# A change to a kernel

A Trainium2 kernel in raw Bass. Each change is traced through the code before it is run; then its result is given, and at the end why.

## The inputs

The reference program's inputs, by name, type and shape:

~~~text
x: float32 [6250, 256]
src: int32 [100000]
dst: int32 [100000]
edge_weight: float32 [100000]
L0_mix_Wqkv: float32 [768, 256]
L0_mix_bqkv: float32 [768]
L0_mix_Wproj: float32 [256, 256]
L0_mix_bproj: float32 [256]
L0_mix_temperature: float32 [1, 8, 1, 1]
L0_ffn_gate_w: float32 [256, 16]
L0_ffn_gate_b: float32 [16]
L0_ffn_w1: float32 [16, 256, 512]
L0_ffn_b1: float32 [16, 512]
L0_ffn_w2: float32 [16, 512, 256]
L0_ffn_b2: float32 [16, 256]
L0_ffn_gamma: float32 [256]
L0_ffn_beta: float32 [256]
~~~

## The kernel

This version passes the check below. Parts that the changes do not touch are left out, as marked.

~~~python
from contextlib import ExitStack
import concourse.bass as bass
from concourse import mybir
ALU = mybir.AluOpType
ACT = mybir.ActivationFunctionType
AX = mybir.AxisListType
F32 = mybir.dt.float32
I32 = mybir.dt.int32
BF16 = mybir.dt.bfloat16
U32 = mybir.dt.uint32
P = 128
N = 6250
E = 100000
C = 256
H, D = 8, 32
X = 16
F = 512
FC = F // P
NT = 50
NP = NT * P
EB = 8
GB = 12
NBK = 49
CT = 16
NCH = 49
ET = NCH * CT
assert ET * P >= E and NBK * P >= N
NB = 112
NRB = NB * EB // 64
assert NB * EB * P >= E + NBK * (2 * P - 1) and NRB * 64 == NB * EB
DUMMY = 1024 * P
SPREAD = (N - P) // (P - 1)
assert SPREAD * (P - 1) + P - 1 < N
CW = CT * P + P
WID = NBK * CT
TG = 112
NTG = WID // TG
assert TG * NTG == WID and TG % CT == 0
BEND = [7, 14, 21, 28, 35, 42, 47, 49]
OHA = 6
CAP = (ET + 4) * P
LW = DUMMY + NBK * CAP
BIG = 16384
DW = 48
VK = 3 * D + 1
LG = 2 * D + 1
NK = NBK
QB = 4
NQB = (NK + QB - 1) // QB
SKIP = 6
KE = 4
KP = (NK - SKIP) * KE
EP = 440
PER = 11
assert EP % 2 == 0 and 2 * EP <= NB * EB and 2 * EP * P >= E + NBK * (2 * P - 1)
SCALE = float(D) ** 0.25
EPS_N = 1e-12
EPS_LN = 1e-5
U = 5
NU = NT // U
R = NP + P
ZW = C + 4
FT = 113
FTL = FT + 4
assert FT >= (2 * NK * P + X * (P - 1)) // P and FT % 4 == 1
ZR = X * R + 20 * P
def unit_tiles(u):
    return min(U, NK - u * U)
def width(b):
    return min(QB, NK - QB * b)
def batch_of(c):
    return sum(c >= end for end in BEND)
def first_edge(z):
    if z >= 2 * NQB:
        return EP
    if z >= 2 * (NQB - 1):
        left = EP - KP - 2 * PER * (NQB - 1)
        return EP - left + (z % 2) * (left // 2)
    return KP + PER * z
def pair_order():
    order = [("edge", e) for e in range(KP)]
    for z in range(2 * NQB):
        mine = [("edge", e) for e in range(first_edge(z), first_edge(z + 1))]
        if z and z % 2 == 0:
            mine.insert(0, ("proj", QB * (z // 2 - 1)))
            mine.insert(2, ("proj", QB * (z // 2 - 1) + 2))
        order += mine
    order.append(("proj", NK - 1))
    return {what: i for i, what in enumerate(order)}
ORDER = pair_order()
PAIRS = len(ORDER)
def program(nc, x, srcT, dstT, wT, wqkvT, bqkv, wprojT, bproj, temp, gate_w, gate_b, w1, b1T, w2, b2,
            gamma, beta, out):
    with ExitStack() as ctx:
        def sb(name, shape, dt=F32):
            return ctx.enter_context(nc.sbuf_tensor(name, shape, dt))
        def sem(name):
            return ctx.enter_context(nc.semaphore(name))
        def sems(name, n):
            return [sem(f"{name}{i}") for i in range(n)]
        ds = bass.ds
        def window(t, offset, dims):
            a = t
            return bass.AP(tensor=a.tensor, offset=a.offset + offset, ap=[list(a.ap[0])] + dims)
        xn_dram = nc.dram_tensor("xn_dram", [NK * P, C], F32).ap()
        rec_dram = nc.dram_tensor("rec_dram", [2 * LW, 1], I32).ap()
        sort_dram = nc.dram_tensor("sort_dram", [NCH * 2 * CW, 1], I32).ap()
        bkt_dram = nc.dram_tensor("bkt_dram", [NRB, 64], I32).ap()
        z_dram = nc.dram_tensor("z_dram", [ZR, ZW], F32).ap()
        sum_dram = [nc.dram_tensor(f"sum_dram{k}", [NP + P, C], F32).ap() for k in range(2)]
# ... lines 111 to 137 left out
        big = sb("big", [P, 2 * X * 1024])
# ... lines 139 to 172 left out
        qkvb = part([P, 2 * C])
# ... lines 174 to 176 left out
        rn = part([P, 2 * H])
# ... lines 178 to 208 left out
        rows = big[:, ROW0:].rearrange("p (t c) -> p t c", t=NK)
# ... lines 210 to 341 left out
        bank = [ctx.enter_context(nc.psum_tensor(f"bank{k}", [P, 512], F32)) for k in range(4)]
        bqk = ctx.enter_context(nc.psum_tensor("bqk", [P, 1024], F32))
        b67 = ctx.enter_context(nc.psum_tensor("b67", [P, 1024], F32))
# ... lines 345 to 402 left out
        s_dve = sem("s_dve")
# ... lines 404 to 407 left out
        s_xnst = sem("s_xnst")
# ... lines 409 to 420 left out
        s_qr = sem("s_qr")
# ... lines 422 to 454 left out
        ZST = [16 * len(range(k, NU, 3)) for k in range(3)]
        ZSC = [sum(32 * unit_tiles(u) for u in range(k, NU, 3)) for k in range(3)]
# ... lines 457 to 483 left out
        NCONST = 30
        NCLOAD = 16 * 9
        ADDS = [0]
# ... lines 487 to 490 left out
        def _(sp):
            def load_x(i, k):
                u = 2 * i + k
                sp.dma_start(acc[:, ds(u * U, U), :],
                             x[ds(u * U * P, U * P), :].rearrange("(u p) c -> p u c", p=P)).then_inc(s_xin[k], 16)
            sp.dma_start(srcI, srcT).then_inc(s_etab, 16)
            sp.dma_start(dstI, dstT).then_inc(s_etab, 16)
# ... lines 498 to 512 left out
            sp.dma_start(z_dram[X * R:, :].rearrange("(r p) c -> p r c", p=P),
                         pad0.unsqueeze(1).broadcast_to([P, 20, ZW])).then_inc(s_pz, 16)
            def store_sorted(c):
                sp.wait_ge(s_foldS, c + 1)
                sp.dma_start(sort_dram[c * 2 * CW:(c + 1) * 2 * CW, :].rearrange("(w r) o -> w (r o)", w=2)[:, 0:CT * P]
                             .rearrange("w (c s) -> w c s", c=CT),
                             permC[c % 2][0:32, :].bitcast(I32)).then_inc(s_sort[c % 2], 16)
            def store_xn(u):
                sp.wait_ge(s_xn, u + 1)
                n = min(U, NK - u * U)
                sp.dma_start(xn_dram[u * U * P:(u * U + n) * P, :].rearrange("(u p) c -> p u c", p=P),
                             rows[:, u * U:u * U + n, :]).then_inc(s_xnst, 16)
            for c in range(NCH):
                if 0 < c < NU // 2:
# ... lines 527 to 536 left out
            def load_w(m, e):
                if m == 1:
                    sp.dma_start(w1s[:, e], w1[e].rearrange("(c p) f -> p c f", p=P)).then_inc(s_w, 16)
                else:
                    sp.dma_start(w2s[:, e], w2[e].rearrange("(c p) f -> p c f", p=P)).then_inc(s_w, 16)
# ... lines 542 to 556 left out
            with sp.Fori(0, X // 2) as e:
                row = sp.value_load(tailI[0:1, ds(e, 1)], min_val=0, max_val=X * R - P)
                sp.dma_start(z_dram[ds(row, P), :], padrow).then_inc(s_tail, 16)
            for k in range(3):
                sp.wait_ge(s_zsc[k], ZSC[k])
# ... lines 562 to 564 left out
            def load_z(t, k):
                row = sp.value_load(rowI[0:1, ds(t, 1)], min_val=0, max_val=ZR - P)
                sp.dma_start(zt[k], z_dram[ds(row, P), :]).then_inc(s_ztin[k], 16)
            def load_b2(t, k):
                ex = sp.value_load(expI[0:1, ds(t, 1)], min_val=0, max_val=X - 1)
                sp.dma_start(b2t[k], bass.AP(tensor=b2.tensor, offset=b2.offset + ex * C, ap=[[0, P], [1, C]])).then_inc(s_b2in[k], 16)
# ... lines 571 to 602 left out
        def _(pool):
            n = [0]
            def done(ins):
                n[0] += 1
                ins.then_inc(s_const, 1)
            def masked(t, pattern, op, base, cm, fill, also=None):
                pool.wait_ge(s_const, n[0])
                done(pool.affine_select(out=t, in_=t, pattern=pattern, compare_op=op, fill=fill, base=base,
                                        channel_multiplier=cm))
# ... lines 612 to 650 left out
            for m, end in enumerate(BEND):
# ... lines 652 to 660 left out
                if m == 0:
                    pool.wait_ge(s_bpe, 1)
                    pool.wait_ge(s_xn, NU)
                    for u in range(NU):
                        mine = acc[:, u * U:(u + 1) * U, :]
                        pool.tensor_tensor(mine, mine, bprojE.unsqueeze(1).broadcast_to([P, U, C]), ALU.add).then_inc(s_accb, 1)
                for c in range(first, end):
                    pool.wait_ge(s_win[c - first], 16 * (m + 1))
# ... lines 669 to 688 left out
            pool.wait_ge(s_bktst, 16)
            pool.wait_ge(s_xnst, 16 * NU)
            for t in range(2 * EP):
                if t >= GB:
# ... lines 693 to 696 left out
            def scatter_z(u, k):
                pool.wait_ge(s_idxz, u + 1)
                pool.sem_inc(s_here, 1)
                for j in range(unit_tiles(u)):
                    for m in range(2):
                        pool.indirect_dma_start(out=z_dram, in_=zt5[k][:, j, :], in_offset=None,
                                                out_offset=bass.IndirectOffsetOnAxis(ap=idxz[k][:, j, m:m + 1], axis=0)
                                                ).then_inc(s_zsc[k], 16)
# ... lines 705 to 715 left out
            for t in range(FT):
# ... lines 717 to 722 left out
                if 4 <= t < 4 + NK:
                    mine = acc[:, t - 4, :]
                    pool.tensor_tensor(mine, mine, beta_b[:], ALU.add).then_inc(s_xb, 1)
            pool.wait_ge(s_gb, 32)
            for u in range(NU):
                pool.wait_ge(s_fn, u + 1)
                n = unit_tiles(u)
                pool.tensor_tensor(zc[u][:, 0:n, :], zc[u][:, 0:n, :], gamma_b.unsqueeze(1).broadcast_to([P, n, C]), ALU.mult).then_inc(s_gm, 1)
        @block.scalar
        def _(act):
# ... lines 733 to 744 left out
            def answer(q, out_, in_, func, **kw):
                act.wait_ge(s_ask, q + 1)
                act.activation(out_, in_, func, **kw).then_inc(s_act, 1)
            NORM_ASKS = 2 * NU
            def unit_root(u, q):
                answer(q, std5[:], mv[:, ds(u * U, U), 1:2].rearrange("p u o -> p (u o)"), ACT.Sqrt, bias=eps[:])
            def norm_rows(u):
                act.wait_ge(s_ask, 2 * u + 2)
                for j in range(min(U, NK - u * U)):
                    t = u * U + j
                    row = rows[:, ds(t, 1), :].rearrange("p o c -> p (o c)")
                    a = act.activation(row, acc[:, ds(t, 1), :].rearrange("p o c -> p (o c)"), ACT.Identity, scale=rstd[:, ds(t, 1)], bias=nbias[:, ds(t, 1)])
                a.then_inc(s_xn, 1)
            act.wait_ge(s_const, NCONST)
            act.wait_ge(s_cload, NCLOAD)
            def sort_totals(c):
                act.wait_ge(s_tt, c + 1)
                if c >= 2:
                    act.wait_ge(s_tot, c - 1)
                act.activation(ttS[c % 2][0:TG, 0:NTG], ps_tt, ACT.Copy).then_inc(s_ttS, 1)
            def sort_table(c):
                m = batch_of(c)
                act.wait_ge(s_tot, c + 1)
                if m >= 2:
                    act.wait_ge(s_idxs, m - 1)
                act.activation(ntab[m % 2][:, c - (BEND[m - 1] if m else 0), :], ps_tot, ACT.Copy).then_inc(s_totS, 1)
            def sort_perm(c):
                act.wait_ge(s_perm, c + 1)
                if c >= 2:
                    act.wait_ge(s_fold, c - 1)
                act.activation(perm4[c % 2], ps_perm, ACT.Copy).then_inc(s_perm4, 1)
            def sort_fold(c):
                act.wait_ge(s_fold, c + 1)
                if c >= 2:
                    act.wait_ge(s_sort[c % 2], 16 * (c // 2))
                act.activation(permC[c % 2][0:32, :], ps_fold, ACT.Copy).then_inc(s_foldS, 1)
            def sort_slots(c):
                act.wait_ge(s_pk, c + 1)
                if c >= 2:
                    act.wait_ge(s_perm, c - 1)
                for t in range(OHA):
                    act.activation(ohs[c % 2][:, t, :], iotaP, ACT.Square, scale=-1.0, bias=pkF[c % 2][:, 1, t:t + 1]
                                   ).then_inc(s_oha0, 1)
                act.wait_ge(s_oha0, OHA * (c + 1))
                mine = ohs[c % 2][:, 0:OHA, :]
                act.activation(mine, mine, ACT.Relu, scale=-1.0, bias=ones[:, 0:1]).then_inc(s_oha, 1)
            sort_totals(0)
            sort_table(0)
# ... lines 793 to 808 left out
            def offsets(q):
                if 4 * q < 2 * EP:
                    if 4 * q >= 2 * EB:
                        act.wait_ge(s_pair, ORDER["edge", 2 * q - EB + 1] + 1)
                    act.wait_ge(s_recs, NRB)
                    for t in range(4 * q, 4 * q + 4):
                        act.activation(wd[t % (2 * EB)], iotaP, ACT.Square, scale=-1.0, bias=locA[:, t:t + 1]).then_inc(s_off, 1)
            def evac_xT(s, k):
                act.wait_ge(s_xTp, s + 1)
                act.activation(xT[k], ps_xT.rearrange("p (c n) -> p c n", c=2), ACT.Copy).then_inc(s_xT, 1)
            def key_turn(s):
                k = s % 2
                if s >= SKIP:
                    offsets(2 * (s - SKIP) + 2)
                act.wait_ge(s_bias, s + 2)
                if s >= 2:
                    act.wait_ge(s_acc, s - 1)
                act.activation(vk[k][:, :, 0:D], bqk[:, 2 * C:3 * C].rearrange("p (h d) -> p h d", h=H), ACT.Copy).then_inc(s_vb, 1)
                act.activation(sq, qkvb, ACT.Square).then_inc(s_sq, 1)
                answer(NORM_ASKS + s, nrm, ss, ACT.Sqrt)
                if s < NK - 1:
                    evac_xT(s + 1, 1 - k)
                if s >= SKIP:
                    offsets(2 * (s - SKIP) + 3)
                act.wait_ge(s_kd, s + 1)
                act.activation(vk[k][:, :, D:2 * D], kd[k][:, :, 0:D], ACT.Copy)
                act.activation(vk[k][:, :, 2 * D + 1:VK], kd[k][:, :, 0:D], ACT.Square).then_inc(s_kx, 1)
            act.wait_ge(s_pz, 16)
            evac_xT(0, 0)
            for s in range(NK):
                if s == SKIP:
                    offsets(0)
                    offsets(1)
                key_turn(s)
            def turn_q(z):
                n = P * width(z // 2)
                act.wait_ge(s_qT, z + 1)
                if z >= 2:
                    act.wait_ge(s_ym, 16 * (z - 1))
                    act.wait_ge(s_t, z - 1)
                act.activation(qT[z % 2][:, 0:n], ps_X[:, 0:n], ACT.Copy)
                act.activation(sqq[z % 2][:, 0:n], ps_X[:, 0:n], ACT.Square).then_inc(s_qTc, 1)
            def query_half(z):
                n = P * width(z // 2)
                mine = [e // 2 + 2 for e in range(first_edge(z), first_edge(z + 1)) if e % 2 == 0]
                for g in range(4):
                    for q in mine[g:g + 1]:
                        offsets(q)
                    for h in range(4):
                        m = 16 * z + 4 * g + h
                        act.wait_ge(s_sel, m + 1)
                        if m >= 8:
                            act.wait_ge(s_ym, m - 7)
                        act.activation(feat[g % 2][h][:, 0:n], bank[h][:, 0:n], ACT.Square).then_inc(s_feat, 1)
                    if g == 2 and z < 2 * NQB - 1:
                        turn_q(z + 1)
                for q in mine[4:]:
                    offsets(q)
            turn_q(0)
            for z in range(2 * NQB):
                query_half(z)
            def gate_root(u):
                act.wait_ge(s_gst, u + 1)
                n = unit_tiles(u)
                act.activation(std5[:, 0:n], mv[:, u * U:u * U + n, 1:2].rearrange("p u o -> p (u o)"), ACT.Sqrt, bias=eps[:]
                               ).then_inc(s_grt, 1)
            def gate_z(u):
                k = u % 3
                act.wait_ge(s_gsc, u + 1)
                if u >= 3:
                    act.wait_ge(s_zst[k], 16 * (u // 3))
                    act.wait_ge(s_zsc[k], 32 * U * (u // 3))
                for j in range(unit_tiles(u)):
                    t = u * U + j
                    act.activation(zt5[k][:, j, 0:C], acc[:, t, :], ACT.Identity, scale=rstd[:, t:t + 1], bias=nbias[:, t:t + 1]
                                   ).then_inc(s_z, 1)
            def gate_exp(u):
                act.wait_ge(s_df, u + 1)
                n = unit_tiles(u)
                act.activation(ew[:, 0:n], df[:, 0:n], ACT.Exp).then_inc(s_ew, 1)
            def gate_turn(u):
                for j in range(unit_tiles(u)):
                    g = (U * (u % 2) + j) % 2
                    act.wait_ge(s_zTp, u * U + j + 1)
                    act.activation(zT[g], ps_zT[g].rearrange("p (c n) -> p c n", c=2), ACT.Copy).then_inc(s_zT, 1)
            for u in range(NU):
                gate_root(u)
# ... lines 896 to 902 left out
            with act.Fori(X // 2, X) as e:
                row = act.value_load(tailI[0:1, ds(e, 1)], min_val=0, max_val=X * R - P)
                act.dma_start(z_dram[ds(row, P), :], padrow).then_inc(s_tail, 16)
            def evac_zT(t, k):
                act.wait_ge(f_zT, t + 1)
                act.activation(zT[k % 2], ps_zT[k % 2].rearrange("p (c n) -> p c n", c=2), ACT.Copy).then_inc(f_zTe, 1)
            def weigh(t, k):
                act.wait_ge(f_yo, t + 3)
                act.wait_ge(f_meta, t + 1)
                act.activation(yo[k], yo[k], ACT.Copy, scale=wslot[k][:]).then_inc(f_ys, 1)
            def expert(t, k, more=True):
                ex = act.value_load(expI[0:1, ds(t, 1)], min_val=0, max_val=X - 1)
                act.wait_ge(f_hT, t + 1)
                for c in range(FC):
                    a = act.activation(hT[k % 2][:, c, :], ps_hT[k % 2][:, c * P:(c + 1) * P], ACT.Relu,
                                       bias=b1c[:, ds(ex * FC + c, 1)])
                a.then_inc(f_hTe, 1)
                if more:
                    evac_zT(t + 2, k)
# ... lines 922 to 935 left out
            def combine_root(u):
                act.wait_ge(s_cst, u + 1)
                n = unit_tiles(u)
                act.activation(std5[:, 0:n], mv[:, u * U:u * U + n, 1:2].rearrange("p u o -> p (u o)"), ACT.Sqrt, bias=eps[:]
                               ).then_inc(s_crt, 1)
            def combine_rows(u):
                act.wait_ge(s_csc, u + 1)
                for j in range(unit_tiles(u)):
                    t = u * U + j
                    a = act.activation(zc[u][:, j, :], zc[u][:, j, :], ACT.Identity, scale=rstd[:, t:t + 1], bias=nbias[:, t:t + 1])
                a.then_inc(s_fn, 1)
            for u in range(NU):
# ... lines 948 to 950 left out
        def _(v):
            n = [0]
            base = [0]
            def mark(ins):
                n[0] += 1
                ins.then_inc(s_dve, 1)
                return base[0] + n[0]
            def need(k):
                v.wait_ge(s_dve, k)
            def join():
                v.wait_ge(s_dve, base[0] + n[0])
            def link(ins):
                mark(ins)
                join()
            def loop(first, last, body):
                start = base[0] + n[0]
                per = body_steps[body]
                with v.Fori(first, last) as i:
                    base[0], n[0] = start + (i - first) * per, 0
                    body(i, False)
                    assert n[0] == per, n[0]
                base[0], n[0] = start + (last - first) * per, 0
            def flat(a):
                return a.rearrange("p o c -> p (o c)")
            def tile(t):
                return flat(acc[:, ds(t, 1), :])
            v.sem_inc(s_bias, 1)
            v.sem_inc(f_yo, 2)
            def row_stats(row, mv_of, n=U):
                for j in range(n):
                    mark(v.bn_stats(st[:, j, :], row(j)))
                join()
                v.sem_inc(s_here, 1)
                for j in range(n):
                    mark(v.bn_aggr(mv5[:, j, :], st[:, j, :]))
                join()
                link(v.tensor_copy(mv_of, mv5[:, 0:n, :]))
            def row_scales(mean, r, b, q):
                v.wait_ge(s_act, q + 1)
                link(v.reciprocal(r, std5[:]))
                link(v.scalar_tensor_tensor(out=b, in0=mean, scalar=-1.0, in1=r, op0=ALU.mult, op1=ALU.mult))
            def unit_scales(u, q):
                cols = ds(u * U, U)
                row_scales(mv[:, cols, 0:1].rearrange("p u o -> p (u o)"), rstd[:, cols], nbias[:, cols], q)
                v.sem_inc(s_ask, 1)
            def norm_stats(u, i, k):
                v.wait_ge(s_xin[k], 16 * (i + 1))
                row_stats(lambda j: tile(u * U + j), mv[:, ds(u * U, U), :])
            def norm_step(u):
                if 0 < u <= NU:
                    unit_scales(u - 1, u - 1)
                if u < NU:
                    norm_stats(u, u // 2, u % 2)
                    v.sem_inc(s_ask, 1)
            def count(c):
                k = c % 2
                if c >= 2:
                    v.wait_ge(s_rank, c - 1)
                v.tensor_tensor(Bm[k], bktB[:, c * CT:(c + 1) * CT].unsqueeze(1).broadcast_to([P, NBK, CT]), iotaB,
                                ALU.is_equal).then_inc(s_B, 1)
            def places(m):
# ... lines 1012 to 1018 left out
                N_ = ntab[k][:, 0:w, 0:NBK]
                S_ = ntab[k][:, 0:w, NBK:2 * NBK]
# ... lines 1021 to 1065 left out
            def sort_chunk(c):
                k = c % 2
                sl = slice(c * CT, (c + 1) * CT)
                v.wait_ge(s_rank, c + 1)
                v.tensor_reduce(rawI, ps_rank[k].rearrange("p (b t) -> p t b", t=CT), AX.X, ALU.max).then_inc(s_pos, 1)
# ... lines 1071 to 1080 left out
                if c >= 2:
                    v.wait_ge(s_perm, c - 1)
                at = mark(v.tensor_tensor(hit, iotaC.unsqueeze(1).broadcast_to([P, CT, CT]),
                                          pkF[k][:, 0, :].unsqueeze(2).broadcast_to([P, CT, CT]), ALU.is_equal))
                mark(v.tensor_tensor(ohs[k][:, OHA:CT, :], iotaP.unsqueeze(1).broadcast_to([P, CT - OHA, P]),
                                     pkF[k][:, 1, OHA:CT].unsqueeze(2).broadcast_to([P, CT - OHA, P]), ALU.is_equal))
                need(at)
                mark(v.tensor_tensor(lw[k][:, :, 0, :], hit, packed[:, sl].unsqueeze(2).broadcast_to([P, CT, CT]), ALU.mult))
                mark(v.tensor_tensor(lw[k][:, :, 1, :], hit, wE[:, sl].unsqueeze(2).broadcast_to([P, CT, CT]), ALU.mult))
                if c <= NU:
                    norm_step(c)
# ... lines 1092 to 1147 left out
            def sort_finish():
# ... lines 1149 to 1157 left out
                link(v.tensor_tensor(fbeg, fend, fncolI, ALU.subtract))
                mark(v.scalar_tensor_tensor(out=fsel, in0=bbase, scalar=1.0 / P, in1=fbeg, op0=ALU.mult, op1=ALU.subtract))
                join()
                mark(v.tensor_scalar(fsel, fsel, -128.0, None, ALU.add))
                wide = [P, NRB, NBK]
                v.wait_ge(s_perm, NCH)
                mark(v.tensor_tensor(sel13, fend.unsqueeze(1).broadcast_to(wide), colj.unsqueeze(2).broadcast_to(wide), ALU.is_gt))
                mark(v.tensor_tensor(sel13b, fbeg.unsqueeze(1).broadcast_to(wide), colj.unsqueeze(2).broadcast_to(wide), ALU.is_gt))
                join()
                mark(v.tensor_reduce(bk13, sel13, AX.X, ALU.add))
                link(v.tensor_tensor(sel13b, sel13, sel13b, ALU.subtract))
                link(v.tensor_tensor(sel13b, sel13b, fsel.unsqueeze(1).broadcast_to(wide), ALU.mult))
                link(v.tensor_reduce(row13, sel13b, AX.X, ALU.add))
                v.tensor_tensor(idxr[:], row13, rowj, ALU.add).then_inc(s_idxr, 1)
                v.tensor_scalar(bk13I[:], bk13, -1.0, float(NBK), ALU.mult, ALU.add).then_inc(s_bkt, 1)
            def unpack():
                for g in range(NRB):
                    cols = slice(64 * g, 64 * (g + 1))
                    v.wait_ge(s_rect, g + 1)
                    mark(v.tensor_copy(wA[:, cols], ps_rec[g % 2][:, 64:P]))
                    link(v.tensor_copy(rpk[:, 0, :], ps_rec[g % 2][:, 0:64]))
                    mark(v.tensor_scalar(dstA[:, cols], rpk[:, 0, :], 7, None, ALU.arith_shift_right))
                    link(v.tensor_scalar(rpk[:, 1, :], rpk[:, 0, :], 127, None, ALU.bitwise_and))
                    v.tensor_copy(locA[:, cols], rpk[:, 1, :]).then_inc(s_recs, 1)
            def qrow(t):
                return flat(rows[:, ds(t, 1), :])
            def weights(q):
                if 4 * q < 2 * EP:
                    mine = wdA[:, 4 * q % (2 * EB):4 * q % (2 * EB) + 4, :]
                    v.wait_ge(s_off, 4 * (q + 1))
                    v.scalar_tensor_tensor(out=mine, in0=mine, scalar=0.0,
                                           in1=wA[:, 4 * q:4 * q + 4].unsqueeze(2).broadcast_to([P, 4, P]),
                                           op0=ALU.is_equal, op1=ALU.mult).then_inc(s_d, 1)
            def collect_edge(t):
                p = ORDER["edge", t // 2]
                bk = v.value_load(tileB[0:1, t:t + 1], min_val=0, max_val=NT - 1)
                mine = flat(acc[:, ds(bk, 1), :])
                v.wait_ge(s_pair, p + 1)
                v.wait_ge(s_add, ADDS[p])
                v.tensor_tensor(mine, mine, ps_pair[p % 2][:, 0:C], ALU.add).then_inc(s_add, 1)
            def collect_proj(i):
                p = ORDER["proj", i]
                v.wait_ge(s_pair, p + 1)
                for j in range(min(2, NK - i)):
                    v.wait_ge(s_add, ADDS[p] + j)
                    v.tensor_tensor(tile(i + j), tile(i + j), ps_pair[p % 2][:, C * j:C * (j + 1)], ALU.add).then_inc(s_add, 1)
            def edge(e):
                if e % 2 == 0:
                    weights(e // 2 + 2)
                collect_edge(2 * e)
            def shifted(k, h):
                return v.tensor_tensor(kk[k][:, h], window(kd[k], h * DW, [[0, 16], [1, D]]),
                                       window(kd[k], h * DW + 1, [[1, 16], [1, D]]), ALU.mult)
            def key_turn(s):
                k = s % 2
                e = KE * (s - SKIP)
                def edges(a, b):
                    if s >= SKIP:
                        for i in range(a, b):
                            edge(e + i)
                v.wait_ge(s_qkv, s + 1)
                if s:
                    v.wait_ge(s_kk, s)
                    v.wait_ge(s_sq, s)
                v.tensor_tensor(qkvb, bqk[:, 0:2 * C], bqkv_b, ALU.add).then_inc(s_bias, 1)
                if s >= SKIP:
                    weights(e // 2 + 2)
                v.wait_ge(s_sq, s + 1)
                link(v.tensor_reduce(ss, sq.rearrange("p (g d) -> p g d", d=D), AX.X, ALU.add))
                link(v.scalar_tensor_tensor(out=ss, in0=ss, scalar=1e-30, in1=ssc, op0=ALU.max, op1=ALU.mult))
                v.sem_inc(s_ask, 1)
                if s >= SKIP:
                    collect_edge(2 * e)
                v.wait_ge(s_act, NU + s + 1)
                link(v.tensor_scalar(nrm, nrm, EPS_N, None, ALU.max))
                link(v.reciprocal(rn, nrm))
                link(v.tensor_tensor(rn, rn, fac, ALU.mult))
                if s == NK - 1:
                    link(v.tensor_scalar(rn[:, H:2 * H], rn[:, H:2 * H], vmask, None, ALU.mult))
                qh = qkvb[:, 0:C].rearrange("p (h d) -> p h d", h=H)
                kh = qkvb[:, C:2 * C].rearrange("p (h d) -> p h d", h=H)
                rq = rn[:, 0:H].unsqueeze(2)
                rk_ = rn[:, H:2 * H].unsqueeze(2)
                if s >= 2:
                    v.wait_ge(s_acc, s - 1)
                    v.wait_ge(s_kx, s - 1)
                mark(v.tensor_tensor(kd[k][:, :, 0:D], kh, rk_.broadcast_to([P, H, D]), ALU.mult))
                mark(v.tensor_tensor(kd[k][:, :, D:DW], kh[:, :, 0:16], rk_.broadcast_to([P, H, 16]), ALU.mult))
                if s == 0:
                    v.wait_ge(s_xnst, 16 * NU)
                v.tensor_tensor(qrow(s).rearrange("p (h d) -> p h d", h=H), qh, rq.broadcast_to([P, H, D]), ALU.mult
                                ).then_inc(s_qr, 1)
                join()
                v.sem_inc(s_kd, 1)
                for h in range(3):
                    shifted(k, h)
                edges(1, 2)
                for h in range(3, 6):
                    shifted(k, h)
                edges(2, 3)
                shifted(k, 6)
                shifted(k, 7).then_inc(s_kk, 1)
                edges(3, KE)
            def finish_moments():
                v.wait_ge(s_acc, NK)
                for a in range(2):
                    mark(v.tensor_scalar(fin[a], bank[a][:], 0.5, None, ALU.mult))
                mark(v.tensor_copy(ling, bank[2][:, 0:H // 2 * LG]))
                join()
                for a in range(2):
                    mark(v.tensor_scalar(fin[a][:, 480:512], fin[a][:, 480:512], 0.5, None, ALU.mult))
                join()
                v.sem_inc(s_fin, 1)
                v.wait_ge(s_finT, 1)
                for a in range(2):
                    mark(v.tensor_copy(m2T[a].rearrange("p g f -> p (g f)"), bank[a][:]))
                mark(v.tensor_copy(selT.rearrange("p g f -> p (g f)"), bank[3][:]))
                join()
                v.sem_inc(s_m2T, 1)
                heads = [P, 4, D]
                blk4 = blk.rearrange("p (j d) -> p j d", j=4)
                for a in range(2):
                    wide = [ps_mom[a][:, 33 * m:33 * m + D].unsqueeze(1).broadcast_to(heads) for m in range(3)]
                    mark(v.scalar_tensor_tensor(out=gram[a].rearrange("p (j d) -> p j d", j=4), in0=wide[0], scalar=0.5, in1=blk4,
                                                op0=ALU.mult, op1=ALU.mult))
                    mark(v.tensor_scalar(gvec[a], ps_mom[a][:, D:D + 1], SCALE ** 2, None, ALU.mult))
                    mark(v.scalar_tensor_tensor(out=linT[a].rearrange("p (j d) -> p j d", j=4), in0=wide[1], scalar=SCALE ** 2, in1=blk4,
                                                op0=ALU.mult, op1=ALU.mult))
                    mark(v.tensor_scalar(m16[a].rearrange("p (j d) -> p j d", j=4), wide[2], 0.5, None, ALU.mult))
                    mark(v.tensor_scalar(cvec[a], ps_mom[a][:, 99:100], SCALE ** 4, None, ALU.mult))
                v.wait_ge(s_corr, 1)
                join()
                for a in range(2):
                    mark(v.tensor_tensor(m16[a], m16[a], bank[a][:, 0:P], ALU.subtract))
                join()
                for a in range(2):
                    mark(v.tensor_tensor(m16[a], m16[a], blk, ALU.mult))
                join()
                v.sem_inc(s_mom, 1)
            def query_half(z):
                b, a = z // 2, z % 2
                n = P * width(b)
                mine = [e for what, e in ORDER if what == "edge" and first_edge(z) <= e < first_edge(z + 1)]
                go = iter(mine)
                def next_edge():
                    e = next(go, None)
                    if e is not None:
                        edge(e)
                def next_proj(j):
                    if a == 0 and b and j < width(b - 1):
                        collect_proj(QB * (b - 1) + j)
                next_proj(0)
                next_edge()
                v.wait_ge(s_R, z + 1)
                v.scalar_tensor_tensor(out=dterm[:, 0:n], in0=ps_X[:, 0:n], scalar=gvec[a], in1=qT[a][:, 0:n],
                                       op0=ALU.add, op1=ALU.mult).then_inc(s_t, 1)
                next_proj(2)
                next_edge()
                next_edge()
                next_edge()
                v.wait_ge(s_den, z + 1)
                if z:
                    v.wait_ge(s_o, z)
                v.tensor_scalar(rden[:, 0:n], ps_X[:, 0:n], SCALE ** 4 * N, None, ALU.add).then_inc(s_denr, 1)
                v.wait_ge(s_denr, z + 1)
                for j in range(width(b)):
                    cols = slice(P * j, P * (j + 1))
                    at = mark(v.reciprocal(rden[:, cols], rden[:, cols]))
                    next_edge()
                for e in go:
                    edge(e)
                v.wait_ge(s_ym, 16 * (z + 1))
                need(at)
                v.scalar_tensor_tensor(out=oT[b % 2][a][:, 0:n], in0=ps_Y[:, 0:n], scalar=cvec[a], in1=rden[:, 0:n],
                                       op0=ALU.add, op1=ALU.mult).then_inc(s_o, 1)
            def scales(u, root, done_):
                n = unit_tiles(u)
                cols = slice(u * U, u * U + n)
                v.wait_ge(root, u + 1)
                link(v.reciprocal(rstd[:, cols], std5[:, 0:n]))
                v.scalar_tensor_tensor(out=nbias[:, cols], in0=mv[:, cols, 0:1].rearrange("p u o -> p (u o)"), scalar=-1.0,
                                       in1=rstd[:, cols], op0=ALU.mult, op1=ALU.mult).then_inc(done_, 1)
            def gate_front(u):
                n = unit_tiles(u)
                row_stats(lambda j: tile(u * U + j), mv[:, u * U:u * U + n, :], n)
                v.sem_inc(s_gst, 1)
            def gate_back(u):
                k = u % 3
                n = unit_tiles(u)
                mine = [P, n, X]
                ohn = [oh[m][:, 0:n, :] for m in range(2)]
                v.wait_ge(s_lg, u + 1)
                link(v.tensor_tensor(lg[:, 0:n, :], ps_lg[u % 2][:, 0:n * X].rearrange("p (u e) -> p u e", u=n),
                                     gb_b[:].unsqueeze(1).broadcast_to(mine), ALU.add))
                for j in range(n):
                    mark(v.max(m8[:, j, :], lg[:, j, :]))
# ... lines 1354 to 1361 left out
                for m in range(2):
                    mark(v.tensor_tensor(ohn[m], iota16[:].unsqueeze(1).broadcast_to(mine),
                                         idf[:, 0:n, m:m + 1].broadcast_to(mine), ALU.is_equal))
                join()
                link(v.tensor_tensor(cc[:, 0:n], ohn[0], ohn[1], ALU.add))
# ... lines 1367 to 1390 left out
            def combine_front(u):
                n = unit_tiles(u)
                v.wait_ge(s_zl[u // 2], 64)
                link(v.tensor_tensor(zc[u][:, 0:n, :], zc[u][:, 0:n, :], z1[u][:, 0:n, :], ALU.add))
                row_stats(lambda j: zc[u][:, j, :], mv[:, u * U:u * U + n, :], n)
                v.sem_inc(s_cst, 1)
            def combine_out(u):
                v.wait_ge(s_gm, u + 1)
                n = unit_tiles(u)
                v.tensor_tensor(zc[u][:, 0:n, :], zc[u][:, 0:n, :], acc[:, u * U:u * U + n, :], ALU.add).then_inc(s_fo, 1)
# ... lines 1401 to 1459 left out
            def copy_w(t, k, first=False):
                ex = v.value_load(expI[0:1, ds(t, 1)], min_val=0, max_val=X - 1)
                if not first:
                    v.wait_ge(f_hT, t - 1)
                v.tensor_copy(w1c[k % 2], w1s[:, ds(ex, 1), :, :].rearrange("p o c f -> p (o c) f")).then_inc(f_w, 1)
            def meta(t, k, i):
                v.wait_ge(s_ztin[k % 2], 32 * i + 16 * (k // 2 + 1))
                k, i = k % 4, i + k // 4
                if not (isinstance(i, int) and i == 0):
                    v.wait_ge(s_ysc[k], 16 * i)
                mark(v.tensor_copy(idxy[k][:], zt[k % 2][:, C:C + 1]))
                link(v.scalar_tensor_tensor(out=wmask[:], in0=zt[k % 2][:, C + 1:C + 2], scalar=etau[:, ds(t, 1)],
                                            in1=zt[k % 2][:, C + 2:C + 3], op0=ALU.is_equal, op1=ALU.mult))
                link(v.tensor_tensor(wslot[k][:], wmask[:], zt[k % 2][:, C + 3:C + 4], ALU.add))
                v.sem_inc(f_meta, 1)
            def expert_four(i, first):
                for k in range(4):
                    t = 4 * i + k
                    meta(t + 1, k + 1, i)
                    v.wait_ge(f_y, t + 1)
                    v.wait_ge(s_b2in[k % 2], 32 * i + 16 * (k // 2 + 1))
                    v.tensor_tensor(yo[k], ps_y2[k % 2], b2t[k % 2], ALU.add).then_inc(f_yo, 1)
                    copy_w(t + 3, k + 1)
# ... lines 1483 to 1507 left out
        def _(pe):
            pe.wait_ge(s_const, NCONST)
            pe.wait_ge(s_cload, NCLOAD)
            def totals(c):
                pe.wait_ge(s_B, c + 1)
                if c:
                    pe.wait_ge(s_ttS, c)
                bm = Bm[c % 2].rearrange("p b t -> p (b t)")
                for g in range(NTG):
                    a = pe.matmul(ps_tt[:, g:g + 1], bm[:, TG * g:TG * (g + 1)], onesB[:, 0:1], start=True, stop=True)
                a.then_inc(s_tt, 1)
# ... lines 1519 to 1539 left out
            def permute(c):
                k = c % 2
                pe.wait_ge(s_lw, c + 1)
                pe.wait_ge(s_oha, c + 1)
                if c:
                    pe.wait_ge(s_perm4, c)
                for t in range(CT):
                    a = pe.matmul(ps_perm[32 * (t % 4):32 * (t % 4 + 1), :], lw[k][:, t].rearrange("p w c -> p (w c)"),
                                  ohs[k][:, t, :], start=(t < 4), stop=(t >= CT - 4), skip_group_check=True)
                a.then_inc(s_perm, 1)
            def fold(c):
                pe.wait_ge(s_perm4, c + 1)
                if c:
                    pe.wait_ge(s_foldS, c)
                pe.matmul(ps_fold, fold4, perm4[c % 2], start=True, stop=True).then_inc(s_fold, 1)
# ... lines 1555 to 1568 left out
            def turn_records():
                for g in range(NRB):
                    pe.wait_ge(s_rg[g // 2], 32)
                    if g >= 2:
                        pe.wait_ge(s_recs, g - 1)
                    pe.transpose(ps_rec[g % 2], rg[g], ident[:]).then_inc(s_rect, 1)
            def open_pair(p):
                if p >= 2:
                    pe.wait_ge(s_add, ADDS[p - 1])
            def edge(e):
                p = ORDER["edge", e]
                open_pair(p)
                for j in range(2):
                    t = 2 * e + j
                    if e % 2 == 0 and j == 0:
                        pe.wait_ge(s_d, e // 2 + 1)
                    if j == 0:
                        pe.wait_ge(s_gath[e % (GB // 2)], 32 * (e // (GB // 2) + 1))
                    a = pe.matmul(ps_pair[p % 2][:, 0:C], wd[t % (2 * EB)], gx[t % GB], start=(j == 0), stop=(j == 1))
                a.then_inc(s_pair, 1)
            def proj(i):
                p = ORDER["proj", i]
                b = i // QB
                pe.wait_ge(s_o, 2 * b + 2)
                open_pair(p)
                for j in range(min(2, NK - i)):
                    cols = slice(P * (i + j - QB * b), P * (i + j - QB * b + 1))
                    for c in range(2):
                        a = pe.matmul(ps_pair[p % 2][:, C * j:C * (j + 1)], oT[b % 2][c][:, cols], wproj[:, c, :],
                                      start=(c == 0), stop=(c == 1))
                a.then_inc(s_pair, 1)
# ... lines 1600 to 1617 left out
            def turn_xn(s):
                if s:
                    pe.wait_ge(s_bias, s + 1)
                for c in range(2):
                    a = pe.transpose(ps_xT[:, c * P:(c + 1) * P], rows[:, s, c * P:(c + 1) * P], ident[:])
                a.then_inc(s_xTp, 1)
            def project_in(s):
                pe.wait_ge(s_xT, s + 1)
                if s:
                    pe.wait_ge(s_vb, s)
                for lo, hi in ((0, 512), (512, 3 * C)):
                    for c in range(2):
                        a = pe.matmul(bqk[:, lo:hi], xT[s % 2][:, c, :], wqkv[:, c, lo:hi], start=(c == 0), stop=(c == 1))
                a.then_inc(s_qkv, 1)
            def key_turn(s):
                def edges(a, b):
                    if s >= SKIP:
                        for i in range(a, b):
                            edge(KE * (s - SKIP) + i)
# ... lines 1637 to 1681 left out
            def turn_q(z):
                b, c = z // 2, z % 2
                if z:
                    pe.wait_ge(s_denr, z)
                for j in range(width(b)):
                    a = pe.transpose(ps_X[:, P * j:P * (j + 1)], rows[:, QB * b + j, P * c:P * (c + 1)], ident[:])
                a.then_inc(s_qT, 1)
            def select(z, g):
                n = P * width(z // 2)
                for h in range(4):
                    m = 16 * z + 4 * g + h
                    if m >= 4:
                        pe.wait_ge(s_feat, m - 3)
                    pe.matmul(bank[h][:, 0:n], sel[D * h:D * (h + 1), g, :], qT[z % 2][D * h:D * (h + 1), 0:n],
                              start=True, stop=True).then_inc(s_sel, 1)
            def answer(z, g):
                b, c = z // 2, z % 2
                n = P * width(b)
                if g == 0 and z:
                    pe.wait_ge(s_o, z)
                for h in range(4):
                    pe.wait_ge(s_feat, 16 * z + 4 * g + h + 1)
                    pe.matmul(ps_Y[D * h:D * (h + 1), 0:n], m2T[c][:, g, D * h:D * (h + 1)], feat[g % 2][h][:, 0:n],
                                  start=(g == 0), stop=(g == 3), skip_group_check=True).then_inc(s_ym, 1)
            def answer_rest(z):
                b, c = z // 2, z % 2
                n = P * width(b)
                pe.matmul(ps_Y[:, 0:n], m16[c], sqq[c][:, 0:n], start=False, stop=False, skip_group_check=True)
                pe.matmul(ps_Y[:, 0:n], linT[c], qT[c][:, 0:n], start=False, stop=False, skip_group_check=True)
            def query_half(z):
                b, c = z // 2, z % 2
                n = P * width(b)
                go = iter(range(first_edge(z), first_edge(z + 1)))
                def next_edge():
                    e = next(go, None)
                    if e is not None:
                        edge(e)
                def next_proj(j):
                    if c == 0 and b and j < width(b - 1):
                        proj(QB * (b - 1) + j)
                pe.wait_ge(s_qTc, z + 1)
                select(z, 0)
                next_proj(0)
                next_edge()
                pe.matmul(ps_X[:, 0:n], gram[c], qT[c][:, 0:n], start=True, stop=True).then_inc(s_R, 1)
                select(z, 1)
                next_proj(2)
                next_edge()
                answer(z, 0)
                next_edge()
                pe.wait_ge(s_t, z + 1)
                pe.matmul(ps_X[:, 0:n], blk, dterm[:, 0:n], start=True, stop=True).then_inc(s_den, 1)
                next_edge()
                select(z, 2)
                answer(z, 1)
                next_edge()
                answer_rest(z)
                if z < 2 * NQB - 1:
                    turn_q(z + 1)
                select(z, 3)
                next_edge()
                answer(z, 2)
                for e in go:
                    edge(e)
                answer(z, 3)
            pe.wait_ge(s_mom, 1)
            turn_q(0)
            for z in range(2 * NQB):
                query_half(z)
            proj(NK - 1)
            def logits(u, k):
                n = unit_tiles(u)
                def turn(j):
                    g = (U * k + j) % 2
                    pe.wait_ge(s_z, u * U + j + 1)
                    for c in range(2):
                        a = pe.transpose(ps_zT[g][:, c * P:(c + 1) * P], zt5[u % 3][:, j, c * P:(c + 1) * P], ident[:])
                    a.then_inc(s_zTp, 1)
                turn(0)
                for j in range(n):
                    if j < n - 1:
                        turn(j + 1)
                    pe.wait_ge(s_zT, u * U + j + 1)
                    for c in range(2):
                        a = pe.matmul(ps_lg[k][:, j * X:(j + 1) * X], zT[(U * k + j) % 2][:, c, :], gw[:, c, :],
                                      start=(c == 0), stop=(c == 1))
                a.then_inc(s_lg, 1)
            def rank(u):
                n = unit_tiles(u)
                mine = ps_rk[:, 0:n * X]
                pe.wait_ge(s_cc, u + 1)
                pe.matmul(mine, upper[:], cc[:, 0:n].rearrange("p u e -> p (u e)"), start=True, stop=False, skip_group_check=True)
                pe.matmul(mine.rearrange("p (u e) -> p u e", u=n), ones[:], crun[:].unsqueeze(1).broadcast_to([P, n, X]),
                          start=False, stop=False, skip_group_check=True)
                for j in range(n - 1):
# ... lines 1777 to 1788 left out
            def turn_z(t, k):
                for c in range(2):
                    a = pe.transpose(ps_zT[k % 2][:, P * c:P * (c + 1)], zt[k % 2][:, P * c:P * (c + 1)], ident[:])
                a.then_inc(f_zT, 1)
            def hidden(t, k):
                pe.wait_ge(f_zTe, t + 3)
                pe.wait_ge(f_w, t + 1)
                pe.wait_ge(f_hTe, t + 1)
                for f in range(FC):
                    for c in range(2):
                        a = pe.matmul(ps_hT[k % 2][:, f * P:(f + 1) * P], w1c[k % 2][:, c, f * P:(f + 1) * P],
                                      zT[k % 2][:, c, :], start=(c == 0), stop=(c == 1))
                a.then_inc(f_hT, 1)
# ... lines 1802 to 1807 left out
            with pe.Fori(0, FT // 4) as i:
                for k in range(4):
# ... lines 1810 to 1812 left out
                    turn_z(t + 2, k + 2)
                    ex = pe.value_load(expI[0:1, ds(t, 1)], min_val=0, max_val=X - 1)
                    pe.wait_ge(f_hTe, t + 3)
                    pe.wait_ge(f_yo, t + 1)
                    for c in range(FC):
                        a = pe.matmul(ps_y2[k % 2], hT[k % 2][:, c, :], w2s[:, ds(ex, 1), c, :].rearrange("p o f -> p (o f)"),
                                      start=(c == 0), stop=(c == FC - 1))
                    a.then_inc(f_y, 1)
# ... lines 1821 to 1823 left out
            for c in range(FC):
                a = pe.matmul(ps_y2[0], hT[0][:, c, :], w2s[:, ds(ex, 1), c, :].rearrange("p o f -> p (o f)"),
                              start=(c == 0), stop=(c == FC - 1))
            a.then_inc(f_y, 1)
def kernel(x, src, dst, edge_weight, L0_mix_Wqkv, L0_mix_bqkv, L0_mix_Wproj, L0_mix_bproj, L0_mix_temperature,
# ... lines 1829 to 1832 left out
    def edges(a, fill=0):
        a = np.asarray(a)
        full = np.full((ET * P,), fill, a.dtype)
        full[:E] = a
        return np.ascontiguousarray(full.reshape(-1, P).T)
    xp = np.zeros((NP, C), np.float32)
    xp[:N] = np.asarray(x)
# ... lines 1840 to 1850 left out
    args = [nc.dram_tensor(k, a.shape, mybir.dt.from_np(a.dtype), kind="ExternalInput").ap() for k, a in arrays.items()]
    args.append(nc.dram_tensor("y_out", (NK * P, C), F32, kind="ExternalOutput").ap())
    program(nc, *args)
    r = run_bass_kernel_spmd(nc, [arrays], core_ids=[0])
    return r.results[0]["y_out"][:N]
~~~

## The check

Each version is built for the chip and then run in the instruction-level simulator with its race detector on. The run must end, and the outputs must be finite and agree with the reference within bounds. A version can fail by a data race, a semaphore race, a deadlock, NaN or inf, wrong values, a read of memory that it has not written, or a refusal by the build. The simulator fills memory that was never written with NaN and refuses most reads of bytes that still belong to an earlier tile.

## Change 1, to the kernel above

~~~diff
--- before.py
+++ after.py
@@ -833,7 +833,11 @@
                 act.wait_ge(s_kd, s + 1)
                 act.activation(vk[k][:, :, D:2 * D], kd[k][:, :, 0:D], ACT.Copy)
                 act.activation(vk[k][:, :, 2 * D + 1:VK], kd[k][:, :, 0:D], ACT.Square).then_inc(s_kx, 1)
+                for h in range(H):
+                    mine = slice(D * h, D * (h + 1))
+                    act.activation(rows[:, s, mine], qkvb[:, mine], ACT.Copy, scale=rn[:, h:h + 1]).then_inc(s_qr, 1)
             act.wait_ge(s_pz, 16)
+            act.wait_ge(s_xnst, 16 * NU)
             evac_xT(0, 0)
             for s in range(NK):
                 if s == SKIP:
@@ -1179,8 +1183,6 @@
                     mark(v.tensor_scalar(dstA[:, cols], rpk[:, 0, :], 7, None, ALU.arith_shift_right))
                     link(v.tensor_scalar(rpk[:, 1, :], rpk[:, 0, :], 127, None, ALU.bitwise_and))
                     v.tensor_copy(locA[:, cols], rpk[:, 1, :]).then_inc(s_recs, 1)
-            def qrow(t):
-                return flat(rows[:, ds(t, 1), :])
             def weights(q):
                 if 4 * q < 2 * EP:
                     mine = wdA[:, 4 * q % (2 * EB):4 * q % (2 * EB) + 4, :]
@@ -1219,6 +1221,7 @@
                 if s:
                     v.wait_ge(s_kk, s)
                     v.wait_ge(s_sq, s)
+                    v.wait_ge(s_qr, H * s)
                 v.tensor_tensor(qkvb, bqk[:, 0:2 * C], bqkv_b, ALU.add).then_inc(s_bias, 1)
                 if s >= SKIP:
                     weights(e // 2 + 2)
@@ -1234,19 +1237,13 @@
                 link(v.tensor_tensor(rn, rn, fac, ALU.mult))
                 if s == NK - 1:
                     link(v.tensor_scalar(rn[:, H:2 * H], rn[:, H:2 * H], vmask, None, ALU.mult))
-                qh = qkvb[:, 0:C].rearrange("p (h d) -> p h d", h=H)
                 kh = qkvb[:, C:2 * C].rearrange("p (h d) -> p h d", h=H)
-                rq = rn[:, 0:H].unsqueeze(2)
                 rk_ = rn[:, H:2 * H].unsqueeze(2)
                 if s >= 2:
                     v.wait_ge(s_acc, s - 1)
                     v.wait_ge(s_kx, s - 1)
                 mark(v.tensor_tensor(kd[k][:, :, 0:D], kh, rk_.broadcast_to([P, H, D]), ALU.mult))
                 mark(v.tensor_tensor(kd[k][:, :, D:DW], kh[:, :, 0:16], rk_.broadcast_to([P, H, 16]), ALU.mult))
-                if s == 0:
-                    v.wait_ge(s_xnst, 16 * NU)
-                v.tensor_tensor(qrow(s).rearrange("p (h d) -> p h d", h=H), qh, rq.broadcast_to([P, H, D]), ALU.mult
-                                ).then_inc(s_qr, 1)
                 join()
                 v.sem_inc(s_kd, 1)
                 for h in range(3):
@@ -1260,6 +1257,7 @@
                 edges(3, KE)
             def finish_moments():
                 v.wait_ge(s_acc, NK)
+                v.wait_ge(s_qr, H * NK)
                 for a in range(2):
                     mark(v.tensor_scalar(fin[a], bank[a][:], 0.5, None, ALU.mult))
                 mark(v.tensor_copy(ling, bank[2][:, 0:H // 2 * LG]))
@@ -1745,6 +1743,7 @@
                     edge(e)
                 answer(z, 3)
             pe.wait_ge(s_mom, 1)
+            pe.wait_ge(s_qr, H * NK)
             turn_q(0)
             for z in range(2 * NQB):
                 query_half(z)
~~~

### Trace

1. Hunks in order.
 - ACT `key_turn(s)` gains eight activations. They write `rows[:, s, mine]` from `qkvb[:, mine]` with scale `rn[:, h:h+1]`, each adding 1 to `s_qr`.
 - ACT gains `act.wait_ge(s_xnst, 16 * NU)` before `evac_xT(0, 0)`.
 - The DVE helper `qrow` is removed.
 - DVE `key_turn` gains `v.wait_ge(s_qr, H * s)` for s ≥ 1, before the write of `qkvb`.
 - DVE loses `qh`, `rq`, its `s_xnst` wait at s = 0 and the query product with its `s_qr` increment.
 - `finish_moments` gains `v.wait_ge(s_qr, H * NK)`.
 - PE gains the same wait before `turn_q(0)`.

2. Operands. For h = 0 the slice is columns 0:32, and for h = 7 it is 224:256, so the eight writes cover 256 columns, the query part of `qkvb = part([P, 2 * C])`. `rows` has shape [P, 49, 256], so `rows[:, s, mine]` is [P, 32] on both sides. The scale `rn[:, h:h+1]` is a [P, 1] pointer. The Trainium skill's ScalarE page lets scale be a per-partition pointer, and the kernel already uses `ACT.Copy, scale=wslot[k][:]`. All operands are in SBUF. This is legal.

3. Arithmetic. The old product was `qh` times `rn[:, 0:H]` broadcast over D. The new one multiplies head h by column h of the same `rn`. `vmask` touches only `rn[:, H:2 * H]`, so the last turn's queries see no mask in either form. Values stay the same up to rounding.

4. Are `rn` and `qkvb` ready when ACT reads them? DVE writes `rn` through `link(...)`, each a mark followed by `join()`. The two `kd` products, `join()` and `v.sem_inc(s_kd, 1)` come later. ACT first passes `act.wait_ge(s_kd, s + 1)`. `qkvb` is signalled on its own instruction by `s_bias`. With the initial 1, turn 0 brings it to 2, and ACT waits `s + 2` = 2 early in its turn; at s = 20 it is 22, at s = 48 it is 50. Both reads are ordered on completions.

5. Can DVE overwrite `qkvb` or `rn` while ACT still reads?
 - Turn 1 waits `s_qr` ≥ 8, all of turn 0's increments.
 - Turn 20 waits 160, exactly turns 0 to 19.
 - Turn 48 waits 384.
 The wait stands before `v.tensor_tensor(qkvb, ...)`, and every `rn` write of the turn follows it. Increments come from ACT alone, attached to activations on a strict FIFO, so no other source can supply a count. After turn 48, `finish_moments` waits 392. The eight ACT writes are disjoint and only read `rn`, so no dependency on the same engine arises among them.

6. Does the write of `rows[:, s]` collide with the PE read of the normalised rows? `turn_xn(s)` reads them and raises `s_xTp` to s + 1; `evac_xT(s, ...)` waits for that. For s = 0 this is `evac_xT(0, 0)` before the loop; for s = 20 it runs in ACT's turn 19; for s = 48 in turn 47. Each precedes the new write. `turn_xn(s + 1)` touches another row block, so those bytes never meet.

7. The removed `s_xnst` wait protected `store_xn`, whose DMAs read `rows`. Ten units give 16 each, so 160 is the full count. ACT now waits for 160 before any new write. `store_xn` itself waits `s_xn`, whose increments are on `norm_rows`, and the wait therefore also settles those earlier ACT writes. The DVE product was the only printed DVE write into `rows` during these turns; `kd`, `kk`, `ss` and `nrm` are other buffers.

8. Could the earlier `s_xnst` wait on ACT hang? It blocks `evac_xT(0, 0)`, and with it PE's first projection. The stores need `s_xn`, produced by ACT's `norm_rows` on `unit_scales`; `norm_step` runs within `sort_chunk` for c ≤ NU, that is up to chunk 10 of 49. SP's sorted stores need `s_foldS`, which ACT issues in its sort part. The printed SP lines show no need for a key turn before the stores. Where SP issues each store is left out, so this rests on the printed helpers. A dependence of a store on turn 0's early half would be the only cycle, and nothing printed suggests it.

9. Does the new DVE wait at the start of turn s + 1 form a cycle? ACT must finish turn s.
 - It needs `s_kd` ≥ s + 1, given by DVE in turn s.
 - Before that, `evac_xT(s + 1)` needs PE past `s_bias` ≥ s + 2, given at the start of DVE turn s.
 - `offsets(2 * (s - SKIP) + 3)`, at s = 20, is q = 31 and needs edge 2·31 − 8 + 1 = 55. That is the last edge of turn 19 (4·13 + 3), which DVE can collect in turn 19.
 - DVE's later `edges` in turn s need `s_off`: edge 58 calls `weights(31)`, whose offsets ACT issues before its `s_kd` wait.
 Nothing ACT needs in turn s comes from DVE turn s + 1. At s = 48 ACT skips `evac_xT` and still ends at 392. PE's key turn is partly left out, but the new ACT work adds no demand on PE.

10. `turn_q(0)` reads `rows` on PE. `pe.wait_ge(s_qr, H * NK)` requires 392, so all the ACT writes have landed, and later `turn_q` calls follow in the same PE stream. PE also waits `s_mom`, which follows DVE's own 392 wait.

11. Do other waiters on `s_qr` see the rescaled count? No printed wait on it existed before. A waiter in the left-out part of PE `key_turn` or `moments` would pass earlier at an old threshold; the final read is nevertheless covered by the printed 392 wait.

12. DVE step counts. The removed product used `s_qr`, not `mark`, so `n[0]` and every `s_dve` target are unchanged. The `join()` before `s_kd` still covers both `kd` products. The `s_kx` increment stays ahead of the new activations, which read only `qkvb` and `rn`.

13. Weighing. No fault is met in the printed code. The riskiest new access is ACT's read of the single-buffered `qkvb` and `rn` against DVE's next turn, closed by `v.wait_ge(s_qr, H * s)`. The `rows` overwrite is closed by `act.wait_ge(s_xnst, 16 * NU)` and by `evac_xT`. The residual risk is an unseen user of `s_qr` or an unseen reuse of these buffers. The version is expected to pass.

Verdict before the run: it passes the check (chance of passing: 86 in 100).

### Result

The version passed the check. It also gave the right result on a Trainium2 chip.

## Why change 1 passed

A near version failed with a data race:

~~~text
RaceCondition: Single-core race (core 0)
WRITE(big) without proper synchronization with prior op READ(big) which is Activation instruction #1638, but this WRITE is only synchronized with Activation instructions through #1637.
Prior Instruction I-8263 : ACT Activation out=[dt.float32@big_set+32512:[[32768, 128], [1, 32]]] in=[dt.float32@big_set+6571:[[32768, 128], [1, 32]], 0, dt.float32@big_set+7627:[[32768, 128], [1, 1]], 0] func=ActivationFunctionType.Copy  update:S[s_qr]++1
Current Instruction I-17701 : DVE TensorCopy out=[dt.float32@big_set+7343:[[32768, 128], [1, 512]]] in=[dt.float32@bank1_set:[[512, 128], [1, 512]]]  update:S[s_dve]++1
~~~

From that version to this one:

~~~diff
--- before.py
+++ after.py
@@ -1258,4 +1258,5 @@
             def finish_moments():
                 v.wait_ge(s_acc, NK)
+                v.wait_ge(s_qr, H * NK)
                 for a in range(2):
                     mark(v.tensor_scalar(fin[a], bank[a][:], 0.5, None, ALU.mult))
~~~

The easiest place to break is the end of the key turns. The eight new ACT activations read `qkvb` and `rn`. `v.wait_ge(s_qr, H * s)` protects those reads only while another turn follows: its largest target is 8 × 48 = 384, covering turns 0 to 47. Turn 48 adds eight more, 392 in all. `finish_moments` is DVE's next work, and `v.wait_ge(s_qr, H * NK)` makes it wait for all 392.

The near version lacks that one line. I-8263 writes at 32512, which is `rows` at turn 48, head 0: ROW0 is likely 32768 − 49 × 256 = 20224, and 20224 + 48 × 256 = 32512. It reads its scale, `rn`, at 7627. I-17701 is the copy from `bank1` and writes 512 columns from 7343, that is 7343 to 7854, so it covers 7627. By its source and shape it is `v.tensor_copy(m2T[a]...)` with a = 1. `m2T[1]` thus shares bytes of `big` with `rn`. The remaining order, likely through `s_acc`, reached ACT only through #1637, one short of this read.

In the kernel before the change, DVE itself made the query product, so no ACT read of `rn` was open. The rule comes from the message: a write must be ordered after every earlier read of the same bytes on another engine.

The trace in hindsight. Step 5 decided it, with "After turn 48, `finish_moments` waits 392"; 8 × 49 = 392 recounts correctly. The steps give no reason why that last wait is needed: step 13 ranks only DVE's next turn as the riskiest, though turn 48 has none, and leaves "an unseen reuse of these buffers" as a doubt. The near message shows that this reuse exists, between `rn` and the `m2T[1]` copy, and the 392 wait covers it. Step 8 rested on left-out SP lines and step 11 on left-out PE lines; the pass settles both for this run, with no hang and no failure from an old threshold.

To carry over. When a read of a scratch buffer moves to another engine inside a per-turn loop, check the last turn separately: the wait at the start of the next turn does not cover it, and later code may reuse the bytes under another name.
